# Attention value product with hi/lo V side by side, and its evacuation split over VectorE, ScalarE and GpSimd

A Trainium2 kernel in raw Bass, reviewed for correctness before it was run.

## The reference

~~~python
import numpy as np
import jax
import jax.numpy as jnp
def _softmax(x, axis=-1):
    return jax.nn.softmax(x, axis=axis)
def _gelu(x):
    return jax.nn.gelu(x, approximate=True)
def _silu(x):
    return jax.nn.silu(x)
def _sigmoid(x):
    return jax.nn.sigmoid(x)
def _layernorm(x, axis=-1, eps=1e-05):
    m = jnp.mean(x, axis=axis, keepdims=True)
    v = jnp.var(x, axis=axis, keepdims=True)
    return (x - m) / jnp.sqrt(v + eps)
def _scatter_add(tgt, idx, src, axis=0):
    return tgt.at[idx].add(src)
def _segment_sum(src, seg, n):
    return jax.ops.segment_sum(src, seg, n)
kernel_name = 'mk_seq_preln_d1_jaxref_r8_4eab13'
def setup_inputs(seed: int=0):
    np.random.seed(seed)
    _w = jnp.asarray
    def _L0_attn_setup():
        import jax, jax.numpy as jnp
        import numpy as np
        EMBED_DIM = 128
        BLOCK_SIZE = 256
        key = jax.random.key(seed)
        kx, kk, kq, kv = jax.random.split(key, 4)
        s = 1.0 / np.sqrt(EMBED_DIM)
        x = jax.random.normal(kx, (4, BLOCK_SIZE, EMBED_DIM), dtype=jnp.float32)
        Wk = jax.random.uniform(kk, (EMBED_DIM, EMBED_DIM), jnp.float32, -s, s)
        Wq = jax.random.uniform(kq, (EMBED_DIM, EMBED_DIM), jnp.float32, -s, s)
        Wv = jax.random.uniform(kv, (EMBED_DIM, EMBED_DIM), jnp.float32, -s, s)
        return {'x': x, 'Wk': Wk, 'Wq': Wq, 'Wv': Wv}
    _L0_attn_in = _L0_attn_setup()
    def _L0_ffn_setup():
        import jax, jax.numpy as jnp
        import numpy as np
        B, S, DIM = (2, 256, 128)
        HID = 256
        E, NSH, TOPK = (8, 2, 2)
        def _ffn(x, w1, w2, w3):
            return jax.nn.silu(x @ w1.T) * (x @ w3.T) @ w2.T
        key = jax.random.key(seed)
        ks = jax.random.split(key, 8)
        sc = 0.02
        return {'x': jax.random.normal(ks[0], (B, S, DIM), jnp.float32), 'router_w': jax.random.normal(ks[1], (E, DIM), jnp.float32) * sc, 'expert_bias': jnp.zeros((E,), jnp.float32), 'w1': jax.random.normal(ks[2], (E, HID, DIM), jnp.float32) * sc, 'w3': jax.random.normal(ks[3], (E, HID, DIM), jnp.float32) * sc, 'w2': jax.random.normal(ks[4], (E, DIM, HID), jnp.float32) * sc, 'sw1': jax.random.normal(ks[5], (NSH, HID, DIM), jnp.float32) * sc, 'sw3': jax.random.normal(ks[6], (NSH, HID, DIM), jnp.float32) * sc, 'sw2': jax.random.normal(ks[7], (NSH, DIM, HID), jnp.float32) * sc}
    _L0_ffn_in = _L0_ffn_setup()
    _d = {'L0_attn_x': _L0_attn_in['x'], 'L0_attn_Wk': _L0_attn_in['Wk'], 'L0_attn_Wq': _L0_attn_in['Wq'], 'L0_attn_Wv': _L0_attn_in['Wv'], 'L0_ffn_router_w': _L0_ffn_in['router_w'], 'L0_ffn_expert_bias': _L0_ffn_in['expert_bias'], 'L0_ffn_w1': _L0_ffn_in['w1'], 'L0_ffn_w3': _L0_ffn_in['w3'], 'L0_ffn_w2': _L0_ffn_in['w2'], 'L0_ffn_sw1': _L0_ffn_in['sw1'], 'L0_ffn_sw3': _L0_ffn_in['sw3'], 'L0_ffn_sw2': _L0_ffn_in['sw2']}
    _x0 = _d['L0_attn_x']
    _d['L0_attn_x'] = jax.random.normal(jax.random.fold_in(jax.random.key(seed), 1), (4, 1024, 128), dtype=_x0.dtype)
    del _x0
    return _d
def reference(L0_attn_x, L0_attn_Wk, L0_attn_Wq, L0_attn_Wv, L0_ffn_router_w, L0_ffn_expert_bias, L0_ffn_w1, L0_ffn_w3, L0_ffn_w2, L0_ffn_sw1, L0_ffn_sw3, L0_ffn_sw2):
    def _L0_attn_ref(x, Wk, Wq, Wv):
        import jax, jax.numpy as jnp
        import numpy as np
        EMBED_DIM = 128
        BLOCK_SIZE = 256
        B, T, C = x.shape
        K = jnp.einsum('btc,kc->btk', x, Wk)
        Q = jnp.einsum('btc,kc->btk', x, Wq)
        V = jnp.einsum('btc,kc->btk', x, Wv)
        scores = jnp.einsum('bqc,bkc->bqk', Q, K) / jnp.sqrt(jnp.float32(C))
        causal = jnp.tril(jnp.ones((T, T), dtype=bool))
        scores = jnp.where(causal, scores, -jnp.inf)
        weights = jax.nn.softmax(scores, axis=-1)
        out = jnp.einsum('bqk,bkc->bqc', weights, V)
        return out
    def _L0_ffn_ref(x, router_w, expert_bias, w1, w3, w2, sw1, sw3, sw2):
        import jax, jax.numpy as jnp
        import numpy as np
        B, S, DIM = (2, 256, 128)
        HID = 256
        E, NSH, TOPK = (8, 2, 2)
        def _ffn(x, w1, w2, w3):
            return jax.nn.silu(x @ w1.T) * (x @ w3.T) @ w2.T
        bs, sl, d = x.shape
        xf = x.reshape(-1, d)
        shared = jnp.zeros_like(xf)
        for i in range(sw1.shape[0]):
            shared = shared + _ffn(xf, sw1[i], sw2[i], sw3[i])
        logits = xf @ router_w.T + expert_bias
        rw, sel = jax.lax.top_k(logits, TOPK)
        rw = jax.nn.softmax(rw.astype(jnp.float32), axis=-1).astype(x.dtype)
        onehot = jax.nn.one_hot(sel, E, dtype=x.dtype)
        combine = jnp.einsum('tk,tke->te', rw, onehot)
        def body(acc, ew):
            e1, e3, e2, cw = ew
            acc = acc + cw[:, None] * _ffn(xf, e1, e2, e3)
            return (acc, None)
        out, _ = jax.lax.scan(body, jnp.zeros_like(xf), (w1, w3, w2, combine.T))
        out = out + shared
        return out.reshape(bs, sl, -1)
    x = L0_attn_x
    x = x + _L0_attn_ref(_layernorm(x, axis=-1), L0_attn_Wk, L0_attn_Wq, L0_attn_Wv)
    x = x + _L0_ffn_ref(_layernorm(x, axis=-1), L0_ffn_router_w, L0_ffn_expert_bias, L0_ffn_w1, L0_ffn_w3, L0_ffn_w2, L0_ffn_sw1, L0_ffn_sw3, L0_ffn_sw2)
    return x
_drawn_inputs = setup_inputs
def setup_inputs(seed=0):
    import zlib
    import numpy as np
    out = dict(_drawn_inputs(seed))
    spreads = {'L0_ffn_expert_bias': (0.0, 0.8)}
    factors = {'L0_ffn_router_w': 8.0,
     'L0_ffn_w1': 8.0,
     'L0_ffn_w3': 8.0,
     'L0_ffn_w2': 8.0,
     'L0_ffn_sw1': 4.847,
     'L0_ffn_sw3': 4.826,
     'L0_ffn_sw2': 4.836}
    for name, (base, spread) in spreads.items():
        noise = np.random.default_rng([zlib.crc32(name.encode()), seed]).standard_normal(out[name].shape)
        drawn = base * np.exp(spread * noise) if base else spread * noise
        out[name] = jnp.asarray(drawn.astype(out[name].dtype))
    for name, factor in factors.items():
        out[name] = (out[name] * factor).astype(out[name].dtype)
    return out
~~~

## The kernel before

This version passed the check below.

Parts that the change does not touch are left out, as marked.

~~~python
from contextlib import ExitStack
import concourse.bass as bass
from concourse import mybir
F32 = mybir.dt.float32
F32R = mybir.dt.float32r
BF16 = mybir.dt.bfloat16
I32 = mybir.dt.int32
U32 = mybir.dt.uint32
ALU = mybir.AluOpType
ACT = mybir.ActivationFunctionType
AXX = mybir.AxisListType.X
P = 128
CREDIT = 3
EPS = 1e-5
MASKED = -3.0e38
def done(n):
    return n + 1 + CREDIT
class Chain:
    def __init__(self, eng, sem, per):
        self.eng, self.sem, self.per = eng, sem, per
    def start(self, n):
        self.base, self.k = CREDIT + n * self.per, 0
# ... lines 23 to 33 left out
def build(nc, x, wk, wq, wv, router_w, expert_bias, w1, w3, w2, sw1, sw3, sw2, out, xbuf, ybuf):
    B, T, C = x.shape
    E, HID, _ = w1.shape
    NSH = sw1.shape[0]
    NX = NSH + E
    NTOK = B * T
    NT = NTOK // P
    TB = T // P
    KTOP = 2
    REGION = NTOK + P
    ROW = C + 2
    SLOTS = 4 * -(-((KTOP * NTOK + E * (P - 1)) // P) // 4)
    PAIRS = SLOTS // 2
    SPARE = SLOTS - KTOP * NTOK // P
    GT = 4
    NG = NT // GT
    WCOLS = 2 * HID + HID // P * C
    WBLK = WCOLS // P
    SCALE = float(C) ** -0.5
# ... lines 53 to 55 left out
    with ExitStack() as ctx:
        def sb(name, shape, dt=F32):
            return ctx.enter_context(nc.sbuf_tensor(name, shape, dt))
        def sem(name):
            return ctx.enter_context(nc.semaphore(name))
# ... lines 61 to 66 left out
        SM = 3 * C
# ... lines 68 to 80 left out
        mv = sb("mv", [P, TB, 2])
        veps = sb("veps", [P, TB])
        rstd = sb("rstd", [P, TB])
        shift = sb("shift", [P, TB])
        xn = sb("xn", [P, TB, C])
        xT_hi = sb("xT_hi", [P, T], F32R)
        xT_lo = sb("xT_lo", [P, T], F32R)
        yT_hi = sb("yT_hi", [P, T], F32R)
        yT_lo = sb("yT_lo", [P, T], F32R)
        v_hi = sb("v_hi", [P, T], F32R)
        v_lo = sb("v_lo", [P, T], F32R)
        prob = [sb(f"prob{n}", [P, T]) for n in range(2)]
        pT_hi = [sb(f"pT_hi{n}", [P, T], F32R) for n in range(2)]
        pT_lo = [sb(f"pT_lo{n}", [P, T], F32R) for n in range(2)]
        nmax = sb("nmax", [P, TB])
        rsum = sb("rsum", [P, TB])
        rinv = sb("rinv", [P, TB])
        stats2 = sb("stats2", [P, TB, 6])
        mv2 = sb("mv2", [P, TB, 2])
        veps2_p = sb("veps2_p", [P, TB + NT])
# ... lines 101 to 150 left out
        NC = 8
        CT = NT // NC
        RING = 4
# ... lines 154 to 157 left out
        ps = ctx.enter_context(nc.psum_tensor("ps", [P, 8 * 512], F32))
        def bank(n, cols=512, first=0):
            return ps[:, n * 512 + first:n * 512 + first + cols]
        def tile_of(a, t):
            return a[:, bass.ds(t, 1), :].rearrange("p o c -> p (o c)")
        HBLK = WBLK // 2
        def routed_half(b, j, part):
            half = w_parts[:, :, j % 2 * HBLK:(j % 2 + 1) * HBLK, part, :]
            return half[:, bass.ds(NSH + 2 * b + j // 2, 1), :, :].rearrange("p o m c -> p (o m) c")
        def blocks(a):
            return a.rearrange("p (m c) -> p m c", c=P)
        ORDER = [n // 2 if n % 2 == 0 else TB - 1 - n // 2 for n in range(TB)]
# ... lines 170 to 174 left out
        FILL_BANK = (7, 1, 7, 1, 4, 5)
        CH = [sum(len(chunks(m)) for m in range(k)) for k in range(TB)]
        NCH = CH[-1] + len(chunks(TB - 1))
        def halves(a, k):
            return a.rearrange("p (s h) -> p s h", s=2)[:, :, k * HID:(k + 1) * HID]
        def alone(eng):
            eng.sem_inc(S["passed"], 1)
        s_x0 = sem("s_x0")
# ... lines 183 to 186 left out
        s_rows = [sem(f"s_rows{n}") for n in range(2)]
        s_padw = sem("s_padw")
        s_xg = [sem(f"s_xg{n}") for n in range(4)]
        s_yw = [sem(f"s_yw{n}") for n in range(4)]
        s_yb = [sem(f"s_yb{n}") for n in range(NC)]
        s_out = [sem(f"s_out{n}") for n in range(2)]
        names = ("c_fin row1 wfT wfhi wflo c_const c_norm2 c_yid c_st1 rinv c_st2 c_agg c_rt1 c_rt2 c_tab c_tab2 tabr c_cnt c_n2 zeroed zero2 padpos pow1 pow2 passed const wT whi wlo smT smhi smlo st1 norm1 score nmax prob pT pThi pTlo pv x2 "
                 "fill fhi flo st2 norm2 shift1 shift2 t2 t2hi t2lo lt lthi r3 rt1 rk rt2 tanh rows_sent "
                 "gu silu mul hhi hlo yT yThi back addb tab tx xhi xlo emeta eh esilu emul eth ehhi ehlo ey eyout "
                 "ysent yall ylo fin0 fin").split()
        S = {n: sem("s_" + n) for n in names}
        block = ctx.enter_context(nc.Block())
        def credit(eng, *which):
            for n in which:
                eng.sem_inc(S[n], CREDIT)
        @block.sync
        def _(sp):
            sp.dma_start(x_all[:, 0:TB, :], x_rows[:, 0:TB, :]).then_inc(s_x0, 16)
            for n, w in enumerate((wq, wk, wv)):
                sp.dma_start(wqkv[:, n, :], w).then_inc(s_small, 16)
# ... lines 207 to 214 left out
            for n in range(NSH):
                load_expert(n, sw1[n:n + 1], sw3[n:n + 1], sw2[n:n + 1])
            sp.dma_start(x_all[:, TB:NT, :], x_rows[:, TB:NT, :]).then_inc(s_x1, 16)
            with sp.Fori(0, B) as b:
                for k in range(2):
# ... lines 220 to 247 left out
            with sp.Fori(0, PAIRS // 2 - 1) as i:
                load_slots(i, 2)
                load_slots(i, 3)
            sp.wait_ge(S["yall"], 1)
            for n in range(NC):
                if n >= RING:
                    sp.wait_ge(S["fin"], done(n - RING))
                for k in range(KTOP):
                    src = ybuf[k * NTOK + n * CT * P:k * NTOK + (n + 1) * CT * P, :]
                    sp.dma_start(yb[k][n % RING], src.rearrange("(t p) c -> p t c", p=P)).then_inc(s_yb[n], 16)
            for h in range(2):
                sp.wait_ge(s_out[h], NC // 2 * 16)
        @block.gpsimd
        def _(pl):
            credit(pl, "c_const", "c_norm2", "c_yid", "pow1", "pow2", "ysent", "rows_sent")
            pl.memset(rw_raw[:], 0.0).then_inc(S["zeroed"], 1)
            cc = Chain(pl, S["c_const"], 0)
            cc.start(0)
            for a, value in ((ident, 0.0), (ident_b, 0.0), (ones_b, 1.0), (upper_b, 0.0), (mask_b, 0.0), (mhalf, -0.5),
                             (lower, 1.0), (padrow, 0.0)):
                cc.inc(pl.memset(a[:], value))
            for a, pattern, per_part in ((iota_e, [[1, E]], 0), (region0, [[REGION, E]], 0), (iota_s, [[1, SLOTS]], 0), (row_id, [[NTOK, KTOP], [P, NT]], 1)):
                cc.inc(pl.iota(a[:], pattern=pattern, base=0, channel_multiplier=per_part,
                               allow_small_or_imprecise_dtypes=True))
# ... lines 272 to 281 left out
            cc.wait()
            pl.nop().then_inc(S["const"], 1)
            def rstd_1():
                pl.tensor_tensor(rstd[:], veps[:], mhalf[:], ALU.pow).then_inc(S["pow1"], 1)
            def rstd_2(b):
                pl.wait_ge(S["st2"], done(b))
                alone(pl)
                bt = bass.ds(b * TB, TB)
                pl.tensor_tensor(rstd2_p[:, bt], veps2_p[:, bt], mhalf[:], ALU.pow).then_inc(S["pow2"], 1)
            pl.wait_ge(S["st1"], done(0))
            rstd_1()
            with pl.Fori(0, B - 1) as b:
                pl.wait_ge(S["st1"], done(b + 1))
                rstd_1()
                rstd_2(b)
            rstd_2(B - 1)
            rstd_2(B)
            c2 = Chain(pl, S["c_norm2"], KTOP)
            def row_names(i, off):
                g, par = 2 * i + off, off % 2
                c2.start(g)
                for k in range(KTOP):
                    c2.inc(pl.tensor_copy(xrow[k][par][:, :, C].bitcast(I32), row_id[:, k, bass.ds(g * GT, GT)]))
                c2.end()
            def send(i, off):
                g, par = 2 * i + off, off % 2
                pl.wait_ge(S["row1"], done(KTOP * g + 1))
                pl.wait_ge(S["rt2"], done(g))
                alone(pl)
# ... lines 311 to 343 left out
            def sent_y(i, off):
                for k in range(2):
                    pl.wait_ge(s_yw[2 * (off % 2) + k], (i + off // 2 + 1) * 16)
                pl.nop().then_inc(S["ysent"], 1)
            send_y(0, 0)
            with pl.Fori(0, PAIRS // 2 - 1) as i:
                send_y(i, 1)
                sent_y(i, 0)
                send_y(i, 2)
                sent_y(i, 1)
            send_y(PAIRS // 2 - 1, 1)
            sent_y(PAIRS // 2 - 1, 0)
            sent_y(PAIRS // 2 - 1, 1)
            pl.nop().then_inc(S["yall"], 1)
        @block.scalar
        def _(act):
            credit(act, "c_n2", "norm2", "row1", "wfhi", "whi", "smhi", "prob", "pThi", "fhi", "t2hi", "lthi", "tanh", "silu", "hhi", "yThi",
                   "xhi", "ylo", "esilu", "ehhi")
            def normalise(b, first, last):
                if first == 0:
                    act.wait_ge(S["shift1"], done(b - 1))
                    act.wait_ge(S["fill"], done(6 * b - 3))
                    alone(act)
                for t in range(first, last):
                    act.activation(xn[:, t, :], tile_of(x_all, b * TB + t), ACT.Identity,
                                   bias=shift[:, t:t + 1], scale=rstd[:, t:t + 1]).then_inc(S["norm1"], 1)
            for n, factor in enumerate((1.0, SCALE, 1.0)):
                act.wait_ge(S["smT"], done(0))
                act.activation(sm_hi[:, n * C:(n + 1) * C], bank(7, C, n * C), ACT.Copy, scale=factor).then_inc(S["smhi"], 1)
            for n in range(NSH):
                act.wait_ge(S["wT"], done(n))
                act.activation(w_parts[:, n, :, 0, :], blocks(bank(2 + 2 * n, WCOLS)), ACT.Copy).then_inc(S["whi"], 1)
            def wf_hi(b, j):
                act.wait_ge(S["wfT"], done(4 * b + j))
                alone(act)
                act.activation(routed_half(b, j, 0), blocks(bank(7, HBLK * P)), ACT.Copy).then_inc(S["wfhi"], 1)
            def fill_hi(b, f):
                act.wait_ge(S["fill"], done(6 * b + f))
                dst = (xT_hi, yT_hi, v_hi)[f // 2]
                if f < 4:
                    act.wait_ge(S["score"], done(TB * b - 1))
                else:
                    act.wait_ge(S["pv"], done(TB * b - 1))
                act.activation(dst[:, f % 2 * 512:f % 2 * 512 + 512], bank(FILL_BANK[f]), ACT.Copy).then_inc(S["fhi"], 1)
            def exp(b, k):
                i, n = ORDER[k], TB * b + k
                act.wait_ge(S["nmax"], done(n))
                act.wait_ge(S["pT"], done(NCH * b + (CH[k - 1] if k else 0) - 1))
                act.wait_ge(S["rinv"], done(n - 2))
                act.activation(prob[k % 2][:, 0:(i + 1) * P], bank(2 * (k % 2), (i + 1) * P), ACT.Exp,
                               bias=nmax[:, i:i + 1], accum_out=rsum[:, i:i + 1]).then_inc(S["prob"], 1)
            def pT_split(b, k, h):
                bk, j0, j1 = chunks(k)[h]
                act.wait_ge(S["pT"], done(NCH * b + CH[k] + h))
                act.wait_ge(S["pv"], done(TB * b + k - 2))
                act.activation(pT_hi[k % 2][:, j0 * P:j1 * P], bank(bk, (j1 - j0) * P), ACT.Copy).then_inc(S["pThi"], 1)
            c_n2 = Chain(act, S["c_n2"], GT)
            def normalise2(i, off, first=0, last=GT):
# ... lines 402 to 406 left out
                    c_n2.inc(act.activation(xn[:, par * GT + t, :], tile_of(x_all, g * GT + t), ACT.Identity,
                                            bias=shift2[:, n], scale=rstd2[:, n]))
                if last == GT:
                    c_n2.end()
                    act.nop().then_inc(S["norm2"], 1)
            def t2_hi(i, off, bk=6):
                g = 2 * i + off
                act.wait_ge(S["t2"], done(g))
                act.activation(x2T_hi[off % 2][:], bank(bk), ACT.Copy).then_inc(S["t2hi"], 1)
            def first_exps(b):
                exp(b, 0)
                fill_hi(b, 4)
                exp(b, 1)
                fill_hi(b, 5)
            def batch_act(b, more):
                pT_split(b, 0, 0)
                wf_hi(b, 0)
                for k in range(2, TB):
                    for h in range(len(chunks(k - 1))):
                        pT_split(b, k - 1, h)
                    if k <= 3:
                        wf_hi(b, k - 1)
                    exp(b, k)
                    if k == 4:
                        wf_hi(b, k - 1)
                    if more and 5 <= k <= 6:
                        normalise(b + 1, 4 * (k - 5), 4 * (k - 4))
                    if not more and k == 5:
                        act.wait_ge(S["shift2"], 1)
                        normalise2(0, 0)
                    if not more and k == 6:
                        normalise2(0, 1)
                if more:
                    fill_hi(b + 1, 0)
                else:
                    t2_hi(0, 0, 7)
                pT_split(b, TB - 1, 0)
                if more:
                    fill_hi(b + 1, 1)
                pT_split(b, TB - 1, 1)
                if more:
                    fill_hi(b + 1, 2)
                    fill_hi(b + 1, 3)
                    first_exps(b + 1)
            for f in range(4):
                fill_hi(0, f)
            first_exps(0)
            with act.Fori(0, B - 1) as b:
                batch_act(b, True)
            batch_act(B - 1, False)
            def rows(i, off):
                g, par = 2 * i + off, off % 2
                act.wait_ge(S["rows_sent"], done(g - 2))
                alone(act)
                for k in range(KTOP):
                    act.activation(xrow[k][par][:, :, 0:C], xn[:, par * GT:(par + 1) * GT, :], ACT.Copy).then_inc(S["row1"], 1)
            def lt_bias(i, off, bk=6):
                g = 2 * i + off
                act.wait_ge(S["lt"], done(g))
                act.wait_ge(S["r3"], done(g - 1))
                act.activation(logitT[:], bank(bk)[0:E, :], ACT.Identity, bias=bias_col[:]).then_inc(S["lthi"], 1)
            def unit_silu(g, u):
                n = 4 * g + u
                act.wait_ge(S["gu"], done(n))
                act.wait_ge(S["mul"], done(n - 2))
                act.activation(sil[u % 2][:], bank(2 * (u % 2)), ACT.Silu).then_inc(S["silu"], 1)
            def unit_hi(g, u):
                n = 4 * g + u
                act.wait_ge(S["mul"], done(n))
                act.wait_ge(S["yT"], done(n - 2))
                act.activation(hT_hi[u % 2][:], hid[u % 2][:], ACT.Copy).then_inc(S["hhi"], 1)
            def weights(g):
                act.wait_ge(S["rt1"], done(g))
                act.activation(gapt[:], gap[:], ACT.Tanh, scale=0.5).then_inc(S["tanh"], 1)
            def shared_copy(i, off):
                g = 2 * i + off
                act.wait_ge(S["yT"], done(4 * g + 3))
                act.wait_ge(S["back"], done(g - 1))
                act.activation(shT[:], bank(4), ACT.Copy).then_inc(S["yThi"], 1)
            def shared_act(i, off, route, norm):
                g = 2 * i + off
# ... lines 488 to 502 left out
                if route:
                    unit_silu(g + 1, 1)
                if norm:
                    normalise2(i, off + 2, 0, 2)
                if route:
                    unit_hi(g + 1, 1)
                if norm:
                    normalise2(i, off + 2, 2, GT)
            lt_bias(0, 0, 1)
            rows(0, 0)
            unit_silu(0, 0)
            unit_hi(0, 0)
            weights(0)
            unit_silu(0, 1)
            unit_hi(0, 1)
            act.wait_ge(S["shift2"], 2)
            with act.Fori(0, NG // 2 - 1) as i:
                shared_act(i, 0, True, True)
                shared_act(i, 1, True, True)
            shared_act(NG // 2 - 1, 0, True, False)
            shared_act(NG // 2 - 1, 1, False, False)
            def x_hi(i, off):
                p, par = 2 * i + off, off % 2
                act.wait_ge(S["tx"], done(p))
                act.wait_ge(S["eh"], done(p - 2))
                act.activation(gT_hi[par][:], bank(4, 2 * P), ACT.Copy).then_inc(S["xhi"], 1)
            def e_silu(i, off):
                p, par = 2 * i + off, off % 2
# ... lines 531 to 535 left out
            def h_hi(i, off):
                p, par = 2 * i + off, off % 2
                act.wait_ge(S["eth"], done(p))
                act.wait_ge(S["ey"], done(2 * p - 3))
                act.activation(hT_hi[par][:], bank(5), ACT.Copy).then_inc(S["ehhi"], 1)
            def y_small(i, off, k):
                p, par = 2 * i + off, off % 2
# ... lines 543 to 546 left out
                act.activation(ylo[2 * par + k][:], bank(6 + k, P, P), ACT.Copy,
                               scale=meta[:, bass.ds(2 * p + k, 1), 1]).then_inc(S["ylo"], 1)
            def e_step(i, off, y1=True, h=True, x=True, y0=True, up=True):
                if y1:
                    y_small(i, off - 2, 1)
# ... lines 552 to 566 left out
            L = PAIRS // 2
# ... lines 568 to 576 left out
            for n in range(NC):
                act.wait_ge(S["fin"], done(n))
                t = slice(n * CT, (n + 1) * CT)
                act.dma_start(out_rows[:, t, :], x_all[:, t, :]).then_inc(s_out[n % 2], 16)
        @block.vector
        def _(ve):
# ... lines 583 to 590 left out
            def aggr1(b):
# ... lines 592 to 595 left out
                c1.end()
                ve.tensor_scalar(veps[:], mv[:, :, 1], EPS, None, ALU.add).then_inc(S["st1"], 1)
            ve.memset(stats2[:], 1.0).then_inc(S["zero2"], 1)
            def shift_1(b):
                ve.wait_ge(S["pow1"], done(b))
                ve.scalar_tensor_tensor(out=shift[:], in0=mv[:, :, 0], scalar=-1.0, in1=rstd[:], op0=ALU.mult,
                                        op1=ALU.mult).then_inc(S["shift1"], 1)
            ve.wait_ge(s_x0, 16)
            stats1(0, 0, TB)
            aggr1(0)
            ve.wait_ge(S["smhi"], done(2))
            for n, factor in enumerate((1.0, SCALE, 1.0)):
                c = slice(n * C, (n + 1) * C)
                ve.scalar_tensor_tensor(out=sm_lo[:, c], in0=bank(7, C, n * C), scalar=factor, in1=sm_hi[:, c].bitcast(F32),
                                        op0=ALU.mult, op1=ALU.subtract).then_inc(S["smlo"], 1)
            ve.wait_ge(S["pow1"], done(0))
            for t in range(TB):
                ve.tensor_scalar(xn[:, t, :], x_all[:, t, :], mv[:, t, 0:1], rstd[:, t:t + 1],
                                 ALU.subtract, ALU.mult).then_inc(S["norm1"], 1)
            def shared_lo(n):
                ve.wait_ge(S["whi"], done(n))
                ve.tensor_tensor(w_parts[:, n, :, 1, :], blocks(bank(2 + 2 * n, WCOLS)), w_parts[:, n, :, 0, :].bitcast(F32),
                                 ALU.subtract).then_inc(S["wlo"], 1)
            def wf_lo(b, j):
                ve.wait_ge(S["wfhi"], done(4 * b + j))
                ve.tensor_tensor(routed_half(b, j, 1), blocks(bank(7, HBLK * P)), routed_half(b, j, 0).bitcast(F32),
                                 ALU.subtract).then_inc(S["wflo"], 1)
            def fill_lo(b, f):
                src_hi = (xT_hi, yT_hi, v_hi)[f // 2]
                dst = (xT_lo, yT_lo, v_lo)[f // 2]
                ve.wait_ge(S["fhi"], done(6 * b + f))
                c = slice(f % 2 * 512, f % 2 * 512 + 512)
                ve.tensor_tensor(dst[:, c], bank(FILL_BANK[f]), src_hi[:, c].bitcast(F32), ALU.subtract).then_inc(S["flo"], 1)
            def invert(b, k):
                i = ORDER[k]
                ve.reciprocal(rinv[:, i:i + 1], rsum[:, i:i + 1]).then_inc(S["rinv"], 1)
            def row_max(b, k):
                i, n = ORDER[k], TB * b + k
                ve.wait_ge(S["score"], done(n))
                ve.wait_ge(S["prob"], done(n - 2))
                ve.tensor_reduce(nmax[:, i:i + 1], bank(2 * (k % 2), (i + 1) * P), AXX, ALU.max,
                                 negate=True).then_inc(S["nmax"], 1)
            def pT_rest(b, k, h):
                bk, j0, j1 = chunks(k)[h]
                ve.wait_ge(S["pThi"], done(NCH * b + CH[k] + h))
                ve.tensor_tensor(pT_lo[k % 2][:, j0 * P:j1 * P], bank(bk, (j1 - j0) * P),
                                 pT_hi[k % 2][:, j0 * P:j1 * P].bitcast(F32), ALU.subtract).then_inc(S["pTlo"], 1)
            def add_attn(b, k):
                i, n = ORDER[k], TB * b + k
                ve.wait_ge(S["pv"], done(n))
                ve.wait_ge(S["rinv"], done(n))
                xt = tile_of(x_all, TB * b + i)
                ve.scalar_tensor_tensor(out=xt, in0=bank(6, P), scalar=rinv[:, i:i + 1], in1=xt,
                                        op0=ALU.mult, op1=ALU.add).then_inc(S["x2"], 1)
            c_x2 = Chain(ve, S["c_st2"], TB)
            c_agg = Chain(ve, S["c_agg"], TB)
            def stats_2(b, k):
                ve.wait_ge(S["x2"], done(TB * b + k))
                alone(ve)
                c_x2.inc(ve.bn_stats(stats2[:, ORDER[k], :], tile_of(x_all, TB * b + ORDER[k])))
            def aggr_2(b):
                c_agg.start(b)
                ve.wait_ge(S["st2"], done(b - 1))
                c_x2.wait()
                alone(ve)
                for t in range(TB):
                    c_agg.inc(ve.bn_aggr(mv2[:, t, :], stats2[:, t, :]))
                c_agg.end()
                bt = bass.ds(TB * b, TB)
                ve.tensor_copy(mean2_p[:, bt], mv2[:, :, 0])
                ve.tensor_scalar(veps2_p[:, bt], mv2[:, :, 1], EPS, None, ALU.add).then_inc(S["st2"], 1)
            def shift_2(first, last):
                ve.wait_ge(S["pow2"], done(last // TB))
                t = slice(first, last)
                ve.scalar_tensor_tensor(out=shift2[:, t], in0=mean2[:, t], scalar=-1.0, in1=rstd2[:, t], op0=ALU.mult,
                                        op1=ALU.mult).then_inc(S["shift2"], 1)
            def t2_lo(i, off, bk=6):
                g = 2 * i + off
                ve.wait_ge(S["t2hi"], done(g))
                ve.tensor_tensor(x2T_lo[off % 2][:], bank(bk), x2T_hi[off % 2][:].bitcast(F32),
                                 ALU.subtract).then_inc(S["t2lo"], 1)
            def batch_dve(b, more):
                c_x2.start(b)
# ... lines 679 to 710 left out
                if more:
                    fill_lo(b + 1, 1)
                pT_rest(b, TB - 1, 1)
                invert(b, TB - 1)
                add_attn(b, TB - 2)
                if more:
                    fill_lo(b + 1, 2)
                    fill_lo(b + 1, 3)
                    row_max(b + 1, 0)
                if not more:
                    return
                add_attn(b, TB - 1)
                for k in range(TB - 3, TB):
                    stats_2(b, k)
                if more:
                    row_max(b + 1, 1)
                    fill_lo(b + 1, 4)
                    fill_lo(b + 1, 5)
            shared_lo(0)
            fill_lo(0, 0)
            fill_lo(0, 1)
            shared_lo(1)
            fill_lo(0, 2)
            fill_lo(0, 3)
            row_max(0, 0)
            row_max(0, 1)
            fill_lo(0, 4)
            fill_lo(0, 5)
# ... lines 739 to 745 left out
            def route1(i, off):
# ... lines 747 to 761 left out
                c_rt1.end()
                ve.tensor_tensor(hot_b[:], hot[:, 0], hot[:, 1], ALU.add).then_inc(S["rt1"], 1)
            def route2(i, off):
                g, par = 2 * i + off, off % 2
                c_rt2.start(g)
                ve.wait_ge(S["rk"], done(g))
                ve.wait_ge(S["tanh"], done(g))
                ve.wait_ge(S["rows_sent"], done(g - 2))
                c_rt2.inc(ve.tensor_tensor(place[:], bank(7, GT * E, 64).rearrange("p (t e) -> p t e", e=E),
                                           count[:].unsqueeze(1).broadcast_to([P, GT, E]), ALU.add))
# ... lines 772 to 780 left out
            def unit_mul(g, u):
                n = 4 * g + u
                ve.wait_ge(S["silu"], done(n))
                ve.wait_ge(S["hhi"], done(n - 2))
                ve.tensor_tensor(hid[u % 2][:], sil[u % 2][:], bank(2 * (u % 2) + 1), ALU.mult).then_inc(S["mul"], 1)
            def unit_lo(g, u):
                ve.wait_ge(S["hhi"], done(4 * g + u))
                ve.tensor_tensor(hT_lo[u % 2][:], hid[u % 2][:], hT_hi[u % 2][:].bitcast(F32),
                                 ALU.subtract).then_inc(S["hlo"], 1)
            c_tab = Chain(ve, S["c_tab"], 10)
            def expert_ends():
# ... lines 792 to 804 left out
            def slot_rows():
# ... lines 806 to 809 left out
                ve.scalar_tensor_tensor(out=slot_ri[:], in0=iota_s[:], scalar=float(P), in1=slot_t[:],
                                        op0=ALU.mult, op1=ALU.add).then_inc(S["tabr"], 1)
            def step_tables():
                c = Chain(ve, S["c_tab2"], 8)
# ... lines 814 to 827 left out
            def add_shared(i, off):
                g = 2 * i + off
                ve.wait_ge(S["back"], done(g))
                xg4 = x_all[:, bass.ds(g * GT, GT), :]
                ve.tensor_tensor(xg4, xg4, bank(5).rearrange("p (t c) -> p t c", c=C), ALU.add).then_inc(S["addb"], 1)
            def shared_dve(i, off, route, last=False):
                g = 2 * i + off
# ... lines 835 to 895 left out
            def y_out(i, off, k):
# ... lines 897 to 901 left out
                ve.scalar_tensor_tensor(out=yrow[2 * par + k][:], in0=bank(6 + k, P),
                                        scalar=meta[:, bass.ds(2 * p + k, 1), 1], in1=ylo[2 * par + k][:],
                                        op0=ALU.mult, op1=ALU.add).then_inc(S["eyout"], 1)
            def e_step(i, off, y1=True, h=True, x=True, y0=True, up=True):
                if y1:
                    y_out(i, off - 2, 1)
# ... lines 908 to 922 left out
            L = PAIRS // 2
# ... lines 924 to 934 left out
            for n in range(NC):
                ve.wait_ge(s_yb[n], 2 * 16)
                xc = x_all[:, n * CT:(n + 1) * CT, :]
                c_fin.link(ve.tensor_tensor(xc, xc, yb[0][n % RING], ALU.add))
                ve.tensor_tensor(xc, xc, yb[1][n % RING], ALU.add).then_inc(S["fin"], 1)
        @block.tensor
        def _(pe):
            credit(pe, "wfT", "wT", "smT", "score", "pT", "pv", "fill", "t2", "lt", "r3", "rk", "gu", "yT", "back",
                   "tx", "eh", "eth", "ey")
            def product(dst, a_hi, a_lo, b_hi, b_lo, start=True, stop=True):
                pe.matmul(dst, a_lo, b_hi, start=start, stop=False)
                pe.matmul(dst, a_hi, b_lo, start=False, stop=False)
# ... lines 947 to 966 left out
            def fill(b, f):
                dst = bank(FILL_BANK[f])
                if f < 4:
                    pe.wait_ge(S["flo"], done(6 * b + f - (3 if f < 2 else 2)))
                else:
                    pe.wait_ge(S["pTlo"], done(NCH * b - 1))
# ... lines 973 to 984 left out
            def score(b, k):
                i, n = ORDER[k], TB * b + k
                pe.wait_ge(S["prob"], done(n - 2))
                if k < 2:
                    pe.wait_ge(S["flo"], done(6 * b + 2 + k))
                q = slice(i * P, (i + 1) * P)
                width = (i + 1) * P
                base = 2 * (k % 2)
                for c0 in range(0, width, 512):
                    c1 = min(c0 + 512, width)
                    product(bank(base, c1 - c0, c0), yT_hi[:, q], yT_lo[:, q], xT_hi[:, c0:c1], xT_lo[:, c0:c1],
                            stop=c1 < width)
                pe.matmul(bank(base, P, i * P), ident_b[:], mask_b[:], start=False, stop=True).then_inc(S["score"], 1)
            def p_transpose(b, k, h):
                bk, j0, j1 = chunks(k)[h]
                if h == 0:
                    pe.wait_ge(S["prob"], done(TB * b + k))
                if k == 1:
                    pe.wait_ge(S["flo"], done(6 * b + 4 + h))
                pe.wait_ge(S["pTlo"], done(NCH * b + CH[k] + h - 3))
                for j in range(j0, j1):
                    last = pe.transpose(bank(bk, P, (j - j0) * P), prob[k % 2][:, j * P:(j + 1) * P], ident[:])
                last.then_inc(S["pT"], 1)
            def pv(b, k, h):
                bk, j0, j1 = chunks(k)[h]
                i = ORDER[k]
                pe.wait_ge(S["pTlo"], done(NCH * b + CH[k] + h))
                if h == 0:
                    pe.wait_ge(S["x2"], done(TB * b + k - 1))
                for j in range(j0, j1):
                    c = slice(j * P, (j + 1) * P)
                    last = product(bank(6, P), pT_hi[k % 2][:, c], pT_lo[k % 2][:, c], v_hi[:, c], v_lo[:, c],
                                   start=j == 0, stop=j == i)
                if j1 == i + 1:
                    last.then_inc(S["pv"], 1)
            def t2(i, off, bk=6):
                g, par = 2 * i + off, off % 2
                pe.wait_ge(S["norm2"], done(g))
                pe.wait_ge(S["lthi"], done(g - 1))
                for t in range(GT):
                    last = pe.transpose(bank(bk, P, t * P), xn[:, par * GT + t, :], ident[:])
                last.then_inc(S["t2"], 1)
            def logits_T(i, off, bk=6):
                g = 2 * i + off
                pe.wait_ge(S["t2lo"], done(g))
                product(bank(bk), r_hi, r_lo, x2T_hi[off % 2][:], x2T_lo[off % 2][:]).then_inc(S["lt"], 1)
            def batch_pe(b, more):
                for k in range(TB):
                    score(b, k)
# ... lines 1034 to 1071 left out
            def logits(i, off):
                g = 2 * i + off
                pe.wait_ge(S["lthi"], done(g))
                pe.wait_ge(S["rt2"], done(g - 1))
                alone(pe)
# ... lines 1077 to 1079 left out
            def ranks(i, off):
# ... lines 1081 to 1085 left out
                for t in range(GT - 1):
                    pe.matmul(bank(7, (GT - 1 - t) * E, 64 + (t + 1) * E).rearrange("p (t e) -> p t e", e=E), ones_b[:],
                              hot_b[:, t:t + 1, :].broadcast_to([P, GT - 1 - t, E]), start=False, stop=t == GT - 2)
                pe.matmul(bank(7, GT * E, 128), ones_b[:], hot2, start=True, stop=True).then_inc(S["rk"], 1)
            def unit_up(i, off, u):
                g = 2 * i + off
# ... lines 1092 to 1097 left out
            def unit_down(i, off, u):
# ... lines 1099 to 1101 left out
                if u == 0:
                    pe.wait_ge(S["yThi"], done(g - 1))
                product(bank(4), w_parts[:, xs, 4 + j, 0, :], w_parts[:, xs, 4 + j, 1, :], hT_hi[u % 2][:], hT_lo[u % 2][:],
                        start=u == 0, stop=u == 3).then_inc(S["yT"], 1)
            def shared_back(i, off):
                g = 2 * i + off
                pe.wait_ge(S["yThi"], done(g))
                pe.wait_ge(S["addb"], done(g - 1))
                for t in range(GT):
# ... lines 1111 to 1124 left out
                unit_down(i, off, 3)
                if route:
                    unit_up(i, off + 1, 1)
                    ranks(i, off + 1)
                shared_back(i, off)
            logits(0, 0)
            unit_up(0, 0, 0)
            unit_up(0, 0, 1)
            pe.wait_ge(S["x2"], done(NT - 1))
            ranks(0, 0)
            with pe.Fori(0, NG // 2 - 1) as i:
                shared_pe(i, 0, True)
                shared_pe(i, 1, True)
            shared_pe(NG // 2 - 1, 0, True)
            shared_pe(NG // 2 - 1, 1, False)
            def expert(word, off, m):
                return bass.ds(pe.snap((word >> (12 * (off % 2) + 3 * m)) & 7), 1)
            def x_transpose(i, off):
                p, par = 2 * i + off, off % 2
# ... lines 1144 to 1181 left out
            def step_word(i):
                return pe.value_load(step_wi[0:1, bass.ds(i, 1)])
            def e_step(i, off, word, y1=True, h=True, x=True, y0=True, u=True):
                if y1:
                    down(i, off - 2, 1, word)
# ... lines 1187 to 1209 left out
            L = PAIRS // 2
# ... lines 1211 to 1223 left out
INPUTS = ["L0_attn_x", "L0_attn_Wk", "L0_attn_Wq", "L0_attn_Wv", "L0_ffn_router_w", "L0_ffn_expert_bias",
          "L0_ffn_w1", "L0_ffn_w3", "L0_ffn_w2", "L0_ffn_sw1", "L0_ffn_sw3", "L0_ffn_sw2"]
def kernel(**inputs):
# ... lines 1227 to 1231 left out
    for name in INPUTS:
        a = np.ascontiguousarray(inputs[name])
        arrays[name] = a
        args.append(nc.dram_tensor(name, a.shape, mybir.dt.from_np(a.dtype), kind="ExternalInput").ap())
    shape = arrays["L0_attn_x"].shape
    tokens, experts = shape[0] * shape[1], arrays["L0_ffn_w1"].shape[0]
    out = nc.dram_tensor("out", shape, F32, kind="ExternalOutput").ap()
    xbuf = nc.dram_tensor("xbuf", (experts * (tokens + P) + 8 * P, shape[2] + 2), F32).ap()
    ybuf = nc.dram_tensor("ybuf", (2 * tokens, shape[2]), F32).ap()
# ... lines 1241 to 1244 left out
~~~

## The change

V's high and low parts move into one buffer, `v_parts`, so a single matmul streams `[v_hi | v_lo]` against `pT_hi`. A second matmul adds `pT_lo` times `v_hi`, which replaces the three narrow matmuls per key block. The small half of the result lands in columns 128–255 of bank 6. ScalarE scales it into `attn_lo`, GpSimd adds it to the residual, and VectorE still folds in the main half; the second layernorm's statistics now wait for the GpSimd add.

~~~diff
--- before.py
+++ after.py
@@ -86,10 +86,10 @@
         xT_hi = sb("xT_hi", [P, T], F32R)
         xT_lo = sb("xT_lo", [P, T], F32R)
         yT_hi = sb("yT_hi", [P, T], F32R)
         yT_lo = sb("yT_lo", [P, T], F32R)
-        v_hi = sb("v_hi", [P, T], F32R)
-        v_lo = sb("v_lo", [P, T], F32R)
+        v_parts = sb("v_parts", [P, TB, 2, C], F32R)
+        attn_lo = [sb(f"attn_lo{n}", [P, C]) for n in range(2)]
         prob = [sb(f"prob{n}", [P, T]) for n in range(2)]
         pT_hi = [sb(f"pT_hi{n}", [P, T], F32R) for n in range(2)]
         pT_lo = [sb(f"pT_lo{n}", [P, T], F32R) for n in range(2)]
         nmax = sb("nmax", [P, TB])
@@ -192,9 +192,9 @@
         s_out = [sem(f"s_out{n}") for n in range(2)]
         names = ("c_fin row1 wfT wfhi wflo c_const c_norm2 c_yid c_st1 rinv c_st2 c_agg c_rt1 c_rt2 c_tab c_tab2 tabr c_cnt c_n2 zeroed zero2 padpos pow1 pow2 passed const wT whi wlo smT smhi smlo st1 norm1 score nmax prob pT pThi pTlo pv x2 "
                  "fill fhi flo st2 norm2 shift1 shift2 t2 t2hi t2lo lt lthi r3 rt1 rk rt2 tanh rows_sent "
                  "gu silu mul hhi hlo yT yThi back addb tab tx xhi xlo emeta eh esilu emul eth ehhi ehlo ey eyout "
-                 "ysent yall ylo fin0 fin").split()
+                 "ysent yall ylo alo x3 fin0 fin").split()
         S = {n: sem("s_" + n) for n in names}
         block = ctx.enter_context(nc.Block())
         def credit(eng, *which):
             for n in which:
@@ -258,9 +258,9 @@
             for h in range(2):
                 sp.wait_ge(s_out[h], NC // 2 * 16)
         @block.gpsimd
         def _(pl):
-            credit(pl, "c_const", "c_norm2", "c_yid", "pow1", "pow2", "ysent", "rows_sent")
+            credit(pl, "x3", "c_const", "c_norm2", "c_yid", "pow1", "pow2", "ysent", "rows_sent")
             pl.memset(rw_raw[:], 0.0).then_inc(S["zeroed"], 1)
             cc = Chain(pl, S["c_const"], 0)
             cc.start(0)
             for a, value in ((ident, 0.0), (ident_b, 0.0), (ones_b, 1.0), (upper_b, 0.0), (mask_b, 0.0), (mhalf, -0.5),
@@ -287,15 +287,28 @@
                 pl.wait_ge(S["st2"], done(b))
                 alone(pl)
                 bt = bass.ds(b * TB, TB)
                 pl.tensor_tensor(rstd2_p[:, bt], veps2_p[:, bt], mhalf[:], ALU.pow).then_inc(S["pow2"], 1)
+            def add_small(b, k):
+                n = TB * b + k
+                pl.wait_ge(S["alo"], done(n))
+                pl.wait_ge(S["x2"], done(n))
+                alone(pl)
+                xt = tile_of(x_all, TB * b + ORDER[k])
+                pl.tensor_tensor(xt, xt, attn_lo[k % 2][:], ALU.add).then_inc(S["x3"], 1)
+            def batch_pool(b, more):
+                for k in range(TB):
+                    if more and k == 3:
+                        pl.wait_ge(S["st1"], done(b + 1))
+                        rstd_1()
+                    if k == 4:
+                        rstd_2(b)
+                    add_small(b, k)
             pl.wait_ge(S["st1"], done(0))
             rstd_1()
             with pl.Fori(0, B - 1) as b:
-                pl.wait_ge(S["st1"], done(b + 1))
-                rstd_1()
-                rstd_2(b)
-            rstd_2(B - 1)
+                batch_pool(b, True)
+            batch_pool(B - 1, False)
             rstd_2(B)
             c2 = Chain(pl, S["c_norm2"], KTOP)
             def row_names(i, off):
                 g, par = 2 * i + off, off % 2
@@ -356,9 +369,9 @@
             sent_y(PAIRS // 2 - 1, 1)
             pl.nop().then_inc(S["yall"], 1)
         @block.scalar
         def _(act):
-            credit(act, "c_n2", "norm2", "row1", "wfhi", "whi", "smhi", "prob", "pThi", "fhi", "t2hi", "lthi", "tanh", "silu", "hhi", "yThi",
+            credit(act, "alo", "c_n2", "norm2", "row1", "wfhi", "whi", "smhi", "prob", "pThi", "fhi", "t2hi", "lthi", "tanh", "silu", "hhi", "yThi",
                    "xhi", "ylo", "esilu", "ehhi")
             def normalise(b, first, last):
                 if first == 0:
                     act.wait_ge(S["shift1"], done(b - 1))
@@ -378,14 +391,16 @@
                 alone(act)
                 act.activation(routed_half(b, j, 0), blocks(bank(7, HBLK * P)), ACT.Copy).then_inc(S["wfhi"], 1)
             def fill_hi(b, f):
                 act.wait_ge(S["fill"], done(6 * b + f))
-                dst = (xT_hi, yT_hi, v_hi)[f // 2]
+                half = slice(f % 2 * 512, f % 2 * 512 + 512)
+                dst = (xT_hi[:, half], yT_hi[:, half])[f // 2] if f < 4 else v_parts[:, f % 2 * 4:f % 2 * 4 + 4, 0, :]
+                src = bank(FILL_BANK[f]) if f < 4 else blocks(bank(FILL_BANK[f]))
                 if f < 4:
                     act.wait_ge(S["score"], done(TB * b - 1))
                 else:
                     act.wait_ge(S["pv"], done(TB * b - 1))
-                act.activation(dst[:, f % 2 * 512:f % 2 * 512 + 512], bank(FILL_BANK[f]), ACT.Copy).then_inc(S["fhi"], 1)
+                act.activation(dst, src, ACT.Copy).then_inc(S["fhi"], 1)
             def exp(b, k):
                 i, n = ORDER[k], TB * b + k
                 act.wait_ge(S["nmax"], done(n))
                 act.wait_ge(S["pT"], done(NCH * b + (CH[k - 1] if k else 0) - 1))
@@ -412,10 +427,18 @@
             def t2_hi(i, off, bk=6):
                 g = 2 * i + off
                 act.wait_ge(S["t2"], done(g))
                 act.activation(x2T_hi[off % 2][:], bank(bk), ACT.Copy).then_inc(S["t2hi"], 1)
-            def first_exps(b):
+            def attn_small(b, k):
+                i, n = ORDER[k], TB * b + k
+                act.wait_ge(S["pv"], done(n))
+                act.wait_ge(S["rinv"], done(n))
+                act.wait_ge(S["x3"], done(n - 2))
+                act.activation(attn_lo[k % 2][:], bank(6, P, P), ACT.Copy, scale=rinv[:, i:i + 1]).then_inc(S["alo"], 1)
+            def first_exps(b, more):
                 exp(b, 0)
+                if more:
+                    attn_small(b - 1, TB - 1)
                 fill_hi(b, 4)
                 exp(b, 1)
                 fill_hi(b, 5)
             def batch_act(b, more):
@@ -428,8 +451,9 @@
                         wf_hi(b, k - 1)
                     exp(b, k)
                     if k == 4:
                         wf_hi(b, k - 1)
+                    attn_small(b, k - 2)
                     if more and 5 <= k <= 6:
                         normalise(b + 1, 4 * (k - 5), 4 * (k - 4))
                     if not more and k == 5:
                         act.wait_ge(S["shift2"], 1)
@@ -443,15 +467,16 @@
                 pT_split(b, TB - 1, 0)
                 if more:
                     fill_hi(b + 1, 1)
                 pT_split(b, TB - 1, 1)
+                attn_small(b, TB - 2)
                 if more:
                     fill_hi(b + 1, 2)
                     fill_hi(b + 1, 3)
-                    first_exps(b + 1)
+                    first_exps(b + 1, True)
             for f in range(4):
                 fill_hi(0, f)
-            first_exps(0)
+            first_exps(0, False)
             with act.Fori(0, B - 1) as b:
                 batch_act(b, True)
             batch_act(B - 1, False)
             def rows(i, off):
@@ -508,8 +533,9 @@
                     unit_hi(g + 1, 1)
                 if norm:
                     normalise2(i, off + 2, 2, GT)
             lt_bias(0, 0, 1)
+            attn_small(B - 1, TB - 1)
             rows(0, 0)
             unit_silu(0, 0)
             unit_hi(0, 0)
             weights(0)
@@ -620,13 +646,17 @@
                 ve.wait_ge(S["wfhi"], done(4 * b + j))
                 ve.tensor_tensor(routed_half(b, j, 1), blocks(bank(7, HBLK * P)), routed_half(b, j, 0).bitcast(F32),
                                  ALU.subtract).then_inc(S["wflo"], 1)
             def fill_lo(b, f):
-                src_hi = (xT_hi, yT_hi, v_hi)[f // 2]
-                dst = (xT_lo, yT_lo, v_lo)[f // 2]
                 ve.wait_ge(S["fhi"], done(6 * b + f))
-                c = slice(f % 2 * 512, f % 2 * 512 + 512)
-                ve.tensor_tensor(dst[:, c], bank(FILL_BANK[f]), src_hi[:, c].bitcast(F32), ALU.subtract).then_inc(S["flo"], 1)
+                if f < 4:
+                    c = slice(f % 2 * 512, f % 2 * 512 + 512)
+                    hi, lo = ((xT_hi, xT_lo), (yT_hi, yT_lo))[f // 2]
+                    hi, lo, src = hi[:, c], lo[:, c], bank(FILL_BANK[f])
+                else:
+                    hi, lo = [v_parts[:, f % 2 * 4:f % 2 * 4 + 4, n, :] for n in range(2)]
+                    src = blocks(bank(FILL_BANK[f]))
+                ve.tensor_tensor(lo, src, hi.bitcast(F32), ALU.subtract).then_inc(S["flo"], 1)
             def invert(b, k):
                 i = ORDER[k]
                 ve.reciprocal(rinv[:, i:i + 1], rsum[:, i:i + 1]).then_inc(S["rinv"], 1)
             def row_max(b, k):
@@ -649,9 +679,9 @@
                                         op0=ALU.mult, op1=ALU.add).then_inc(S["x2"], 1)
             c_x2 = Chain(ve, S["c_st2"], TB)
             c_agg = Chain(ve, S["c_agg"], TB)
             def stats_2(b, k):
-                ve.wait_ge(S["x2"], done(TB * b + k))
+                ve.wait_ge(S["x3"], done(TB * b + k))
                 alone(ve)
                 c_x2.inc(ve.bn_stats(stats2[:, ORDER[k], :], tile_of(x_all, TB * b + ORDER[k])))
             def aggr_2(b):
                 c_agg.start(b)
@@ -716,17 +746,16 @@
                 if more:
                     fill_lo(b + 1, 2)
                     fill_lo(b + 1, 3)
                     row_max(b + 1, 0)
-                if not more:
-                    return
-                add_attn(b, TB - 1)
-                for k in range(TB - 3, TB):
-                    stats_2(b, k)
                 if more:
+                    add_attn(b, TB - 1)
+                    stats_2(b, TB - 3)
+                    stats_2(b, TB - 2)
                     row_max(b + 1, 1)
                     fill_lo(b + 1, 4)
                     fill_lo(b + 1, 5)
+                    stats_2(b, TB - 1)
             shared_lo(0)
             fill_lo(0, 0)
             fill_lo(0, 1)
             shared_lo(1)
@@ -1010,12 +1039,13 @@
                 i = ORDER[k]
                 pe.wait_ge(S["pTlo"], done(NCH * b + CH[k] + h))
                 if h == 0:
                     pe.wait_ge(S["x2"], done(TB * b + k - 1))
+                    pe.wait_ge(S["alo"], done(TB * b + k - 1))
                 for j in range(j0, j1):
                     c = slice(j * P, (j + 1) * P)
-                    last = product(bank(6, P), pT_hi[k % 2][:, c], pT_lo[k % 2][:, c], v_hi[:, c], v_lo[:, c],
-                                   start=j == 0, stop=j == i)
+                    pe.matmul(blocks(bank(6, 2 * P)), pT_hi[k % 2][:, c], v_parts[:, j, :, :], start=j == 0, stop=False)
+                    last = pe.matmul(bank(6, P), pT_lo[k % 2][:, c], v_parts[:, j, 0, :], start=False, stop=j == i)
                 if j1 == i + 1:
                     last.then_inc(S["pv"], 1)
             def t2(i, off, bk=6):
                 g, par = 2 * i + off, off % 2
@@ -1130,8 +1160,9 @@
             logits(0, 0)
             unit_up(0, 0, 0)
             unit_up(0, 0, 1)
             pe.wait_ge(S["x2"], done(NT - 1))
+            pe.wait_ge(S["alo"], done(NT - 1))
             ranks(0, 0)
             with pe.Fori(0, NG // 2 - 1) as i:
                 shared_pe(i, 0, True)
                 shared_pe(i, 1, True)
~~~

## The check

The check is the build for the chip, then a run in the instruction-level simulator with its race detector on. The run must end, and the outputs must be finite and agree with the reference within bounds. The ways it can end:

A. it passes
B. a data race: two accesses to the same memory (SBUF, PSUM or DRAM) that nothing orders, a PSUM bank conflict among them
C. a semaphore race: a wait that different increments can meet, or an increment or clear that is not ordered with a wait and can change what the wait sees
D. deadlock or hang: instructions wait on each other for ever, whether the build finds the cycle, the simulator stops, or the run times out
E. NaN or inf turns up in an output or on the way
F. wrong values: finite, but they differ from the reference by more than the check allows
G. a read of memory that was never written or still holds another tile's data, or an access out of bounds
H. the build refuses the kernel: no space, an operand or instruction that the hardware rules do not allow, or a check of the builder such as low-precision accumulation
I. the chip stops the program with an error

## The review, before the run

**PSUM bank 6 (least trusted).**
- PE writes columns 0–255.
- VectorE's `add_attn` reads `bank(6, P)` after `pv` done(n) and `rinv` done(n).
- ScalarE's `attn_small` reads `bank(6, P, P)` after `pv` done(n), `rinv` done(n) and `x3` done(n-2).
- Neither reader waits for the other: `attn_small` has no wait on `x2`, and `add_attn` has none on `alo`.

Two boundary trips leave no hidden order:
- k = 6: ScalarE runs `pT_split(b, TB - 1, 1)` then `attn_small(b, TB - 2)`. VectorE runs `pT_rest(b, TB - 1, 1)`, `invert(b, TB - 1)`, `add_attn(b, TB - 2)`. The shared predecessor is `pThi`; after it the two reads are free to overlap.
- k = 7: VectorE runs `row_max(b + 1, 0)` then `add_attn(b, TB - 1)`. ScalarE runs `exp(b + 1, 0)` then `attn_small`. They share `nmax`, then part.

The columns are disjoint, but the bank and all four quadrants are the same. The Trainium skill's PSUM page says ScalarE and VectorE on one bank and quadrant collide even when both only read, disjoint columns included. The older code keeps such pairs apart. `ve.wait_ge(S["smhi"], done(2))` lets ScalarE finish all three column blocks of bank 7 before VectorE starts. `y_out` consumes `ylo`, so it follows `y_small` on its bank. The new pair breaks that pattern; a wait on `x2` done(n) in `attn_small` would restore it.

**PE against the readers.** `pv` waits for both `x2` and `alo` of n-1. Before `ranks(0, 0)` PE waits for both at NT-1 = 31, before bank 6 is reused. Safe.

**Accumulation.** At j = 0 the 256-column matmul starts the bank; everything after adds. Columns 128–255 never see `stop=True`, but `score` already leaves columns that way. Safe.

**`attn_lo`.** There are two buffers. ScalarE's write n waits for `x3` done(n-2) and GpSimd waits for `alo` done(n). TB is even, so parity carries over batches. Safe.

**`x_all`.** `add_small` waits for `x2`, and `stats_2` now waits for `x3`. Later readers go through `st2`, `pow2` and `shift2`. Safe.

**`rinv`.** The next batch's `invert` of a column follows `stats_2` of the old tile, which follows `x3` and therefore `alo`. Safe.

**`v_parts`.** `fill_hi` 4/5 wait for the previous batch's last `pv`. `fill_lo` follows `fhi`. The `flo` waits in `p_transpose` for k = 1 still precede later products. Shapes are [128, 4, 128] on both sides. Safe.

**Counts.** `alo` gets 8 increments per batch: k = 0–5 in the loop, 6 at the tail, 7 in `first_exps(b + 1, True)`, or after `lt_bias` for the last batch. That makes 32. `x3` also gets 32. Both receive the credit of 3, so done(-1) = 3 and done(-2) = 2 are met.

**Deadlock.** GpSimd reaches `rstd_1` for b+1 only after `add_small(b, 2)`, and `rstd_2(b)` only after `add_small(b, 3)`. If VectorE waits in `shift_1(b + 1)` before `add_attn(b, 2)`, a cycle closes. Those lines are not shown. ScalarE is safe here: `attn_small(b, 3)` precedes both `normalise` and the wait on `shift2` at k = 5. The last trip closes: `stats_2` of k = 7 needs `alo`, whose `attn_small` needs only `pv`, `rinv` and `x3` of k = 5.

**Space and legality.** `v_parts` replaces equal bytes and `attn_lo` adds 1 KiB per partition. GpSimd reads only SBUF. A per-partition `scale` on `ACT.Copy` is already used in `y_small`.

**Numerics.** The same three products are kept and both halves are scaled by `rinv`. Safe.

Chances: A 25%, B 54%, C 2%, D 13%, E 1%, F 2%, G 1%, H 1%, I 1%.

Forecast: B.

## The result

The version failed with a data race.

~~~text
PsumBankConflict: PSUM bank conflict (core 0): Activation READ(ps) and the earlier DVE READ(ps) both use PSUM bank 6, partitions 0-31, and nothing orders them: the earlier instruction is DVE instruction #47 and engine Activation is only synchronized with DVE instructions through #46. Two engines may not access one 2048-byte PSUM bank within the same 32-partition quadrant at the same time, reads included and whether or not their bytes overlap (here partitions 0-127 on DVE and 0-127 on Activation): the bank is one single-ported RAM per partition and the hardware does not arbitrate. On trn2 the NEFF runs to completion and NRT reports TRAINIUM_NC_ERROR_TYPE_PSUM_COLLISION (NRT_EXEC_COMPLETED_WITH_ERR, code 1004), a colliding read can return corrupted data and a colliding Activation or DVE write is mostly dropped; measured for every pairing of a PE write, an Activation read or write and a DVE read or write in one block, clean across quadrants and across banks. Order the two with a semaphore wait, or put them on different banks. (neuron-cc's scheduler fences such pairs, in a pass concourse does not run; Tile serializes the accesses to each PSUM bank.)
Prior Instruction I-2219 : DVE TensorScalarPtr out=[dt.float32@x_all_set:R[DVE_tmp_2217][[4096, 128], [1, 128]]] in=[dt.float32@ps_set+3072:[[4096, 128], [1, 128]], dt.float32@rinv_set:[[8, 128], [1, 1]], dt.float32@x_all_set:R[DVE_tmp_2217][[4096, 128], [1, 128]]] op0=AluOpType.mult reverse0=False op1=AluOpType.add reverse1=False apply_transpose=False is_tensor_scalar_addr=False is_scalar_tensor_tensor=True is_tensor_tensor_scan=False negate_second_output=False  update:S[s_x2]++1
Current Instruction I-1052 : ACT Activation wait:S[s_x3]>=R[Activation_tmp_997] out=[dt.float32@attn_lo0_set:[[128, 128], [1, 128]]] in=[dt.float32@ps_set+3200:[[4096, 128], [1, 128]], 0, dt.float32@rinv_set:[[8, 128], [1, 1]], 0] func=ActivationFunctionType.Copy  update:S[s_alo]++1
~~~

## The repair

A later version passed the same check. Against the failing version:

~~~diff
--- before.py
+++ after.py
@@ -424,20 +424,19 @@
                 if last == GT:
                     c_n2.end()
                     act.nop().then_inc(S["norm2"], 1)
             def t2_hi(i, off, bk=6):
                 g = 2 * i + off
                 act.wait_ge(S["t2"], done(g))
                 act.activation(x2T_hi[off % 2][:], bank(bk), ACT.Copy).then_inc(S["t2hi"], 1)
             def attn_small(b, k):
                 i, n = ORDER[k], TB * b + k
-                act.wait_ge(S["pv"], done(n))
-                act.wait_ge(S["rinv"], done(n))
+                act.wait_ge(S["x2"], done(n))
                 act.wait_ge(S["x3"], done(n - 2))
                 act.activation(attn_lo[k % 2][:], bank(6, P, P), ACT.Copy, scale=rinv[:, i:i + 1]).then_inc(S["alo"], 1)
             def first_exps(b, more):
                 exp(b, 0)
                 if more:
                     attn_small(b - 1, TB - 1)
                 fill_hi(b, 4)
                 exp(b, 1)
                 fill_hi(b, 5)
~~~

## Why

**The two readers.** The failing version gives PSUM bank 6 two evacuating engines. VectorE's `add_attn` reads the main half, `in0=bank(6, P)`. ScalarE's `attn_small` reads the small half:

`act.activation(attn_lo[k % 2][:], bank(6, P, P), ACT.Copy, scale=rinv[:, i:i + 1])`

Bank 6 starts at column 6 × 512 = 3072. The message's `ps_set+3072` on DVE and `ps_set+3200` on Activation are therefore these two reads, 128 columns apart, both on partitions 0-127. The DVE instruction updates `s_x2`. The Activation instruction writes `attn_lo0_set` and updates `s_alo`.

**What orders them.** `add_attn(b, k)` waits for `pv` and `rinv` of n. `attn_small(b, k)` waited for `pv` and `rinv` of n and for `x3` of n-2. Those waits put both reads after the same matmuls and the same reciprocal, but not one after the other. The increment that marks the end of VectorE's read is `x2`, and ScalarE did not wait for it. PE waits for both `x2` and `alo` before it writes bank 6 again, which orders PE against each reader and does nothing between the readers. So the tool finds Activation synchronized only through DVE instruction #46, one short of the read.

**Which trip.** `attn_lo0` means an even k, and the `x3` bound held in a register places the wait in the `Fori`. The boundary call `attn_small(b - 1, TB - 1)` has k = 7 and would name `attn_lo1`, so it is not the reported one.

The tail call with k = 6 falls out as well, if #47 counts VectorE instructions from the start of the program.
- Before the loop the visible ones are 1 memset, 1 epsilon add, 3 `smlo`, 8 `xn`, 2 `shared_lo`, 6 `fill_lo` and 2 `row_max`, which make 23.
- Before `add_attn(b, 6)` the waits and the printed order then force at least 6 `row_max`, 7 `invert`, 6 `add_attn` and 8 `pT_rest`.
- That is 50 already, more than 46.

So the report most likely comes from an earlier even k. The evidence does not settle which one, nor which instruction #46 is. It could be `invert`, which `rinv` covers.

**The repair.** The curing line is `act.wait_ge(S["x2"], done(n))` in `attn_small`. `x2` of n is incremented when `add_attn` completes, so ScalarE's read starts only after VectorE's has ended. The line stands in the function, so it covers every k, the boundary calls included. It is a true ordering and not a silenced check.

The two removed waits play no part in the cure. `add_attn` itself waits for `pv` and `rinv` of n, so `x2` implies both and they became redundant. The `x3` wait is unchanged and guards the reuse of `attn_lo`.

The passing run shows that the new wait closes no cycle. `add_attn` of n needs `pv` of n, and the `alo` that `pv` waits for is that of n-1; VectorE's order inside a batch is in lines left out above. The repaired version passed with the GpSimd order unchanged, so no deadlock lies in `batch_pool` either. The price is that the two evacuations of one tile no longer run side by side.

The run stopped at its first report. Whether other trips of the failing version would also have been reported is not run.

## On a chip

Yes, whenever the two reads overlap in time: the Trainium skill's page on PSUM says that ScalarE and VectorE reading one bank and quadrant together raise `PSUM_COLLISION` even on disjoint columns, that readers mostly get wrong data, and that the run ends with status 1004. The checker reports missing order, so how often these reads would really meet in this kernel is not shown.

## The review in hindsight

The review was right in letter and in cause. The deciding step was to list the readers of bank 6 with their waits and find "`attn_small` has no wait on `x2`, and `add_attn` has none on `alo`", then to apply the bank-and-quadrant rule to disjoint columns. It also named the repair that was later used, a wait on `x2` done(n).

One flaw is real. It worked out only "Two boundary trips", k = 6 and k = 7, and left the ordinary trips k = 0 to 5 unexamined. The report names `attn_lo0`, which rules out k = 7, and the instruction count speaks against k = 6. So neither trip offered as proof is likely the one that failed. In ordinary trips `exp(b, k)` stands before `attn_small(b, k - 2)` and brings in an `nmax` wait that might have ordered the pair. Whether it does depends on VectorE's order in lines left out above, so the review could not have settled these trips, but it could have said so.

The 13% on a deadlock rested on lines not shown and was marked so. The repaired run closes it.

## What to carry to other kernels

When a change splits the evacuation of one PSUM bank between ScalarE and VectorE, look for a wait between the two readers themselves. Waits on a shared producer, and a producer that later waits for both, do not order them. Disjoint columns do not help, and neither does the fact that both only read: the unit is the bank and the 32-partition quadrant. Check that one reader is ordered after the other's completion, for instance by a wait on its completion semaphore, or that the halves lie on different banks or quadrants, and in either case that each reader is still ordered with PE's writes to its bank. Halves on different banks need separate matmuls, since one matmul's output fits one bank.
